# A change to a kernel

A Trainium2 kernel in Tile for eight cores. Each change is traced through the code before it is run; then its result is given, and at the end why.

## The inputs

From the reference program:

~~~python
kernel_name = 'mk_conv_seq_d1_conv_nhwc512_91566b'
~~~

The reference program's inputs, by name, type and shape, before any split over the cores:

~~~text
x: bfloat16 [8, 30, 30, 512]
L0_conv_w_q: bfloat16 [512, 512]
L0_conv_b_q: bfloat16 [512]
L0_conv_w_k: bfloat16 [512, 512]
L0_conv_b_k: bfloat16 [512]
L0_conv_w_v: bfloat16 [512, 512]
L0_conv_b_v: bfloat16 [512]
L0_conv_w_o: bfloat16 [512, 512]
L0_conv_b_o: bfloat16 [512]
L0_conv_dist_bias: bfloat16 [60, 8]
L0_conv_dir_bias: bfloat16 [16, 8]
L0_conv_ln1_g: bfloat16 [512]
L0_conv_ln1_b: bfloat16 [512]
L0_conv_w1: bfloat16 [512, 2048]
L0_conv_b1: bfloat16 [2048]
L0_conv_w2: bfloat16 [2048, 512]
L0_conv_b2: bfloat16 [512]
L0_conv_ln2_g: bfloat16 [512]
L0_conv_ln2_b: bfloat16 [512]
~~~

## The kernel

This version passes the check below.

~~~python
import numpy as np
import ml_dtypes
import concourse.bass as bass
import concourse.tile as tile
from concourse import mybir
from concourse.replica_groups import get_cc_xor_peer_info
BF = mybir.dt.bfloat16
F32 = mybir.dt.float32
AF = mybir.ActivationFunctionType
ALU = mybir.AluOpType
AX = mybir.AxisListType
G = 30
S = G * G
D = 512
NH = 8
DK = 64
FF = 2048
EPS = 1e-5
KT = 120
NKT = 8
SP = KT * NKT
BL = 450
OFF = (0, 128, 256, 322)
PITCH = 60
TR = 62
TN = TR * PITCH
ML = 43 * PITCH
QT = 90
MLQ = 30 * PITCH
BIAS_MAX = 8.0
INV_MIN, INV_MAX = 4e-31, 1.1e26
MW = 2592
GOOD = 2 * 128 * 64 + 2 * 76 * NH
def input_shard_spec():
    return {"x": (("core_a", "core_b", "hbm"), None, None, None)}
def _one_hot_bias_table(sign):
    a = np.arange(TR)[:, None]
    b = np.arange(PITCH)[None, :]
    dh = sign * (a - 29) + 0 * b
    dw = sign * (b - 29) + 0 * a
    dist = np.sqrt(dh.astype(np.float64) ** 2 + dw.astype(np.float64) ** 2)
    di = np.minimum(dist.astype(np.int64), 59)
    ang = np.arctan2(dh.astype(np.float64), dw.astype(np.float64)) + np.pi
    ri = (ang / (2.0 * np.pi) * 16.0).astype(np.int64) % 16
    ri = np.where((dh == 0) & (dw == 0), 0, ri)
    ok = (np.abs(dh) < G) & (np.abs(dw) < G)
    oh = np.zeros((76, TR, PITCH), np.float32)
    for i in range(TR):
        for j in range(PITCH):
            if ok[i, j]:
                oh[di[i, j], i, j] = 1.0
                oh[60 + ri[i, j], i, j] = 1.0
    return oh.reshape(76, TN).astype(ml_dtypes.bfloat16)
def kernel(tc, ins, outs):
    nc = tc.nc
    with (
        tc.sbuf_pool(name="const", bufs=1) as cp,
        tc.sbuf_pool(name="big", bufs=1) as bp,
        tc.sbuf_pool(name="lap", bufs=1) as lp,
        tc.sbuf_pool(name="lap2", bufs=1) as l2,
        tc.sbuf_pool(name="work", bufs=2) as wp,
        tc.sbuf_pool(name="small", bufs=4) as sp,
        tc.psum_pool(name="psS", bufs=3) as psS,
        tc.psum_pool(name="psM", bufs=1) as psM,
        tc.manual_schedule(engines={mybir.EngineType.PE, mybir.EngineType.SP}),
    ):
        _body(tc, nc, ins, outs, cp, bp, lp, l2, wp, sp, psS, psM)
def _body(tc, nc, ins, outs, cp, bp, lp, l2, wp, sp, psS, psM):
    x = ins["x"].rearrange("b h w d -> (b h w) d")
    out = outs[0].rearrange("b h w d -> b (h w) d")
    W = {k[len("L0_conv_"):]: v for k, v in ins.items() if k != "x"}
    onehot_d = nc.inline_tensor(_one_hot_bias_table(1), "bias_onehot")
    onehot_q_d = nc.inline_tensor(_one_hot_bias_table(-1), "bias_onehot_by_query")
    ident_d = nc.inline_tensor(np.eye(128, dtype=np.float32).astype(ml_dtypes.bfloat16), "ident128")
    tab_d = nc.dram_tensor("bias_exp_table", [NH, TN], BF)
    tabq_d = nc.dram_tensor("bias_table_by_query", [NH, TN], F32)
    ctx_d = nc.dram_tensor("ctx_rows", [S, D], BF)
    ident = cp.tile([128, 128], BF, name="ident")
    nc.scalar.dma_start(ident[:], ident_d[:])
    xs = lp.tile([KT, NKT, D], BF, name="xs", offset=0)
    for t in (0, 2, 4):
        nc.sync.dma_start(xs[:, t:t + 2, :], x[t * KT:(t + 2) * KT, :].rearrange("(t p) d -> p t d", p=KT))
    warm = cp.tile([128, 512], BF, name="warm")
    nc.vector.memset(warm[:], 0.0)
    def weight(pool, name, n, **kw):
        w = pool.tile([128, W[name].shape[0] // 128, n], BF, name="t_" + name, **kw)
        return w, W[name][:, :].rearrange("(k p) n -> p k n", p=128)
    wq, wq_d = weight(lp, "w_q", D, offset=24576)
    wk, wk_d = weight(lp, "w_k", D, offset=28672)
    wv, wv_d = weight(lp, "w_v", D, offset=32768)
    wo, wo_d = weight(bp, "w_o", D)
    w1, w1_d = weight(bp, "w1", FF)
    oh = lp.tile([76, TN], BF, name="oh", offset=8192)
    nc.scalar.dma_start(wq[:, :, 0:128], wq_d[:, :, 0:128])
    nc.gpsimd.dma_start(wk[:, :, 0:128], wk_d[:, :, 0:128])
    nc.sync.dma_start(oh[:], onehot_d[:])
    nc.sync.dma_start(xs[:, 6, :], x[6 * KT:7 * KT, :])
    nc.sync.dma_start(xs[0:60, 7, :], x[7 * KT:S, :])
    nc.sync.dma_start(wv[:], wv_d)
    tabs = cp.tile([76, NH], BF, name="tabs")
    def colvec(v):
        return v[:].rearrange("(n p) -> p n", p=128)
    casts = []
    def vec128(name, n, eng):
        raw = cp.tile([128, n], BF, name=name + "_r")
        eng.dma_start(raw[:], colvec(W[name]))
        v = cp.tile([128, n], F32, name=name + "_c")
        casts.append(lambda: nc.gpsimd.tensor_copy(v[:], raw[:]))
        return v
    def row128(name, eng):
        v = cp.tile([128, D], BF, name=name + "_b")
        h = W[name][:]
        eng.dma_start(v[:], bass.AP(h.tensor, h.offset, [[0, 128], [1, D]]))
        return v
    bqk = cp.tile([128, 2, 4], BF, name="bqk")
    nc.gpsimd.dma_start(bqk[:, 0, :], colvec(W["b_q"]))
    nc.gpsimd.dma_start(bqk[:, 1, :], colvec(W["b_k"]))
    nc.scalar.dma_start(tabs[0:60, :], W["dist_bias"][:, :])
    nc.scalar.dma_start(tabs[60:76, :], W["dir_bias"][:, :])
    bv = row128("b_v", nc.sync)
    nc.sync.dma_start(wq[:, :, 128:D], wq_d[:, :, 128:D])
    nc.sync.dma_start(wk[:, :, 128:D], wk_d[:, :, 128:D])
    bqs = cp.tile([128, 4], F32, name="bqs")
    bk = cp.tile([128, 4], F32, name="bk")
    KK = l2.tile([128, 4, SP], BF, name="KK", offset=0)
    Q = l2.tile([128, 4, S], BF, name="Q", offset=7680)
    VA = l2.tile([KT, NKT, NH, DK + 1], BF, name="VA", offset=14880)
    nc.vector.memset(KK[:, :, S:SP], 0.0)
    nc.gpsimd.memset(VA[:, 7, :, :], 0.0)
    nc.gpsimd.memset(VA[:, 0:7, :, DK:DK + 1], 1.0)
    nc.gpsimd.memset(VA[0:60, 7, :, DK:DK + 1], 1.0)
    eps = cp.tile([128, 1], F32, name="eps")
    nc.gpsimd.memset(eps[:], EPS)
    powm = cp.tile([128, 1], F32, name="powm")
    nc.gpsimd.memset(powm[:], -0.5)
    ones = cp.tile([KT, KT], F32, name="ones")
    nc.vector.memset(ones[:], -1.0 / KT)
    xT = lp.tile([128, 4, S], BF, name="xT", offset=36864)
    def keep_warm(n):
        ps = psS.tile([128, 2, 512], F32, name="ps_w", tag="s")
        for _ in range(n):
            nc.tensor.matmul(ps[:, 0, :], warm[:, 0:128], warm[:], start=True, stop=True)
    start = tc.manual_schedule(engines={mybir.EngineType.Activation, mybir.EngineType.DVE, mybir.EngineType.Pool})
    start.__enter__()
    keep_warm(5)
    def x_transposed(t):
        n = KT if t < 7 else 60
        if t % 4 < 2 or t > 3:
            ps = psM.tile([128, 4, 128], BF, name="ps_t", tag="mm" if t % 2 == 0 else "c")
        else:
            ps = psS.tile([128, 4, 128], BF, name="ps_t2", tag="s")
        for k in range(4):
            nc.tensor.transpose(ps[:, k, 0:n], xs[0:n, t, k * 128:(k + 1) * 128], ident[0:n, 0:n])
        dst, src = xT[:, :, t * KT:t * KT + n], ps[:, :, 0:n]
        nc.vector.tensor_copy(dst, src)
    nshift = cp.tile([KT, 4], F32, name="nshift")
    def proj_q(p, b):
        c = slice(b * BL, (b + 1) * BL)
        ps = psM.tile([128, 512], F32, name="ps_q", tag="mm")
        for k in range(4):
            nc.tensor.matmul(ps[:, 0:BL], wq[:, k, p * 128:(p + 1) * 128], xT[:, k, c], start=(k == 0), stop=(k == 3))
        with tc.high_priority():
            nc.vector.tensor_scalar(Q[:, p, c], ps[:, 0:BL], 0.125, bqs[:, p:p + 1], ALU.mult, ALU.add)
    def proj_k(p, b):
        c = slice(b * BL, (b + 1) * BL)
        if p == 0 and b == 0:
            ps = psS.tile([128, 512], F32, name="ps_k0", tag="s")
        else:
            ps = psM.tile([128, 512], F32, name="ps_k", tag="mm")
        for k in range(4):
            nc.tensor.matmul(ps[:, 0:BL], wk[:, k, p * 128:(p + 1) * 128], xT[:, k, c], start=(k == 0), stop=(k == 3))
        with tc.high_priority():
            nc.vector.tensor_scalar_add(KK[:, p, c], ps[:, 0:BL], bk[:, p:p + 1])
    top = {}
    def shift_max(p):
        top[p] = sp.tile([KT, 1], F32, name="cs", tag="cs")
        ps = psS.tile([128, 2, 512], F32, name="ps_e", tag="s")
        for e in range(2):
            r = slice(64 * e, 64 * e + 64)
            nc.tensor.matmul(ps[0:KT, e, 0:128], KK[r, p, KT:2 * KT], Q[r, p, 0:128], start=True, stop=True)
        with tc.high_priority():
            nc.vector.tensor_reduce(top[p][:], ps[0:KT, :, 0:128], AX.XY, ALU.max)
    def shift_mean(p):
        if p == 0:
            ps = psS.tile([128, 512], F32, name="ps_c0", tag="s")
        else:
            ps = psM.tile([128, 512], F32, name="ps_c", tag="c")
        nc.tensor.matmul(ps[0:KT, 0:1], ones[:], top[p][:], start=True, stop=True)
        with tc.high_priority():
            nc.vector.tensor_copy(nshift[:, p:p + 1], ps[0:KT, 0:1])
    def v_tiles(t, p, m=2):
        c = slice(p * 128, (p + 1) * 128)
        ps = psM.tile([128, 4, 128], F32, name="ps_v", tag="mm")
        for s in range(m):
            n = KT if t + s < 7 else 60
            for k in range(4):
                nc.tensor.matmul(ps[0:n, s, :], xT[:, k, (t + s) * KT:(t + s) * KT + n], wv[:, k, c],
                                 start=(k == 0), stop=(k == 3))
        b = bv[:, c]
        for n, w in ((KT, slice(0, m)),) if t + m < 8 else ((KT, slice(0, m - 1)), (60, slice(m - 1, m))):
            nt = w.stop - w.start
            nc.vector.tensor_tensor(VA[0:n, t + w.start:t + w.stop, 2 * p:2 * p + 2, 0:DK],
                                    ps[0:n, w, :].rearrange("p t (h d) -> p t h d", h=2),
                                    bass.AP(b.tensor, b.offset, [[b.ap[0][0], n], [0, nt], [DK, 2], [1, DK]]), ALU.add)
    te = lp.tile([NH, TN], BF, name="te", offset=16384)
    def bias_table(c):
        ps = psS.tile([128, 2, 512], F32, name="ps_b", tag="s")
        for s in range(2):
            o = (2 * c + s) * 465
            nc.tensor.matmul(ps[0:NH, s, 0:465], tabs[:], oh[:, o:o + 465], start=True, stop=True)
        nc.scalar.activation(te[:, 2 * c * 465:(2 * c + 2) * 465].rearrange("h (s n) -> h s n", s=2),
                             ps[0:NH, :, 0:465], AF.Exp)
    for t in range(4):
        x_transposed(t)
    nc.vector.tensor_scalar_mul(bqs[:], bqk[:, 0, :], 0.125)
    nc.vector.tensor_copy(bk[:], bqk[:, 1, :])
    proj_q(0, 0)
    proj_k(0, 0)
    x_transposed(4)
    x_transposed(5)
    shift_max(0)
    bias_table(0)
    bias_table(1)
    x_transposed(6)
    shift_mean(0)
    x_transposed(7)
    bias_table(2)
    bias_table(3)
    good = cp.tile([128, 4], F32, name="good")
    nc.gpsimd.memset(good[:], 0.0)
    junk = cp.tile([128, 64], BF, name="junk")
    def count_good(c, v, lim, op):
        np_, nf = v.shape
        nc.vector.tensor_scalar(junk[0:np_, 0:nf], v, lim, None, op, ALU.add, accum_out=good[0:np_, c:c + 1])
    count_good(0, tabs[:], -BIAS_MAX, ALU.is_ge)
    count_good(1, tabs[:], BIAS_MAX, ALU.is_le)
    nc.sync.dma_start(tab_d[:], te[:])
    th = tab_d[:]
    def bias_tile(p, b):
        m = l2.tile([KT, 2, MW], BF, name="M", tag="M", offset=23200, bufs=2)
        first = 15 * PITCH * (1 - b)
        for e in range(2):
            nc.sync.dma_start(m[:, e, 0:ML], bass.AP(th.tensor, th.offset + (2 * p + e) * TN + first,
                                                     [[PITCH, 4], [1, G], [1, ML]]))
        return m
    RL = cp.tile([128, 16, 4], F32, name="RL")
    last = {}
    def scores(n, t):
        p, b = units[n]
        ps = psS.tile([128, 2, 512], F32, name="ps_s", tag="s")
        for e in range(2):
            r = slice(64 * e, 64 * e + 64)
            nc.tensor.matmul(ps[0:KT, e, 0:BL], KK[r, p, t * KT:(t + 1) * KT], Q[r, p, b * BL:(b + 1) * BL],
                             start=True, stop=True)
        last["ps"] = ps
        return ps
    def weigh(n, t, ps, P, m):
        p, b = units[n]
        pv = P[:, :, t, :]
        nc.scalar.activation(pv, ps[0:KT, :, 0:BL], AF.Exp, bias=nshift[:, p:p + 1])
        o0 = (4 * t + 14) * PITCH + 29
        mv = bass.AP(m.tensor, m.offset + o0, [list(m.ap[0]), [MW, 2], [-PITCH, 15], [-1, G]])
        p4 = pv.rearrange("p e (a c) -> p e a c", c=G)
        eng = nc.gpsimd if t in ((1, 3, 5) if 0 < n < 6 else (1, 5) if n < 7 else ()) else nc.vector
        mults.append((n, lambda: eng.tensor_tensor(p4, p4, mv, ALU.mult)))
    mults = []
    def flush(keep=0):
        while len(mults) > keep:
            mults.pop(0)[1]()
    def group(n, g, P, m):
        pss = [scores(n, t) for t in (2 * g, 2 * g + 1)]
        for t, ps in zip((2 * g, 2 * g + 1), pss):
            weigh(n, t, ps, P, m)
    ctx = bp.tile([128, 8, D], BF, name="ctx")
    pend = []
    def drain(n_, pool=psM, tag="c"):
        for _ in range(n_):
            if not pend:
                return
            C, b, h, P, i = pend.pop(0)
            if C[0] is None:
                C[0] = pool.tile([128, 4, DK + 1], F32, name="C", tag=tag)
            o = OFF[i]
            c = C[0]
            for t in range(NKT):
                nc.tensor.matmul(c[:, i, :], P[:, h % 2, t, o:o + 128], VA[:, t, h, :], start=(t == 0), stop=(t == NKT - 1))
            if i == 3:
                r = RL[:, b * 8 + h, :]
                rb = bass.AP(r.tensor, r.offset, [list(r.ap[0]), list(r.ap[1]), [0, DK]])
                with tc.high_priority():
                    nc.vector.reciprocal(r, c[:, :, DK])
                    nc.vector.tensor_tensor(ctx[:, 4 * b:4 * b + 4, h * DK:(h + 1) * DK], c[:, :, 0:DK], rb, ALU.mult)
    def layer_norm_stats(y, act=False):
        st = sp.tile([128, 6], F32, name="st", tag="st")
        nc.vector.bn_stats(st[:], y)
        mv = sp.tile([128, 2], F32, name="mv", tag="mv")
        nc.vector.bn_aggr(mv[:], st[:])
        rs = sp.tile([128, 1], F32, name="rs", tag="rs")
        if act:
            nc.scalar.activation(rs[:], mv[:, 1:2], AF.Sqrt, bias=eps[:])
            nc.vector.reciprocal(rs[:], rs[:])
        else:
            nc.gpsimd.tensor_scalar_add(rs[:], mv[:, 1:2], EPS)
            nc.gpsimd.tensor_tensor(rs[:], rs[:], powm[:], ALU.pow)
        return mv, rs
    z1 = l2.tile([128, 8, D], BF, name="z1", offset=72736)
    res = l2.tile([128, 8, D], BF, name="res", offset=80928)
    aT = bp.tile([128, 4, S], BF, name="aT")
    xr = bp.tile([128, 8, D], BF, name="xr")
    cTs = [wp.tile([128, 4, 128], BF, name="cT%d" % i, bufs=1) for i in range(4)]
    def oproj_t(j, eng):
        ps = psM.tile([128, 2, 4, 128], BF, name="ps_ct", tag="mm" if j % 4 == 0 and j == 0 or j == 6 else "c")
        for e in range(2):
            for k in range(4):
                nc.tensor.transpose(ps[:, e, k, :], ctx[:, j + e, k * 128:(k + 1) * 128], ident[:])
        if eng is not None:
            for e in range(2):
                oproj_c(j, e, ps, eng)
        return ps
    def oproj_c(j, e, ps, eng):
        if eng is nc.vector:
            with tc.high_priority():
                nc.vector.tensor_copy(cTs[(j + e) % 4][:], ps[:, e, :, :])
        else:
            nc.scalar.activation(cTs[(j + e) % 4][:], ps[:, e, :, :], AF.Copy)
    def oproj_m(j, pool, tag, add=False):
        oproj_ln(j, oproj_mm(j, pool, tag, add))
    def oproj_mm(j, pool, tag, add=False):
        y = pool.tile([128, 512], F32, name="ps_o", tag=tag)
        if not add:
            nc.tensor.matmul(y[:], ident[:], xr[:, j, :], start=True, stop=False)
        for k in range(4):
            nc.tensor.matmul(y[:], cTs[j % 4][:, k, :], wo[:, k, :], start=(add and k == 0), stop=(k == 3))
        if add:
            ys = wp.tile([128, D], F32, name="y", tag="y")
            nc.vector.tensor_tensor(ys[:], y[:], xr[:, j, :], ALU.add)
            return ys
        return y
    def oproj_ln(j, y):
        with tc.high_priority():
            mv, rs = layer_norm_stats(y[:])
            nm = sp.tile([128, 1], F32, name="nmr", tag="nmr")
            nc.gpsimd.tensor_scalar(nm[:], mv[:, 0:1], rs[:], -1.0, ALU.mult, ALU.mult)
            nc.scalar.activation(z1[:, j, :], y[:], AF.Identity, bias=nm[:], scale=rs[:])
    def residual(b):
        for j in range(4 * b, 4 * b + 4):
            nc.vector.tensor_tensor(res[:, j, :], z1[:, j, :], vecs["g1r"][:], ALU.mult)
            nc.vector.tensor_tensor(res[:, j, :], res[:, j, :], vecs["b12"][:], ALU.add)
    def to_features(b, ks=range(4)):
        for k in ks:
            ps = psS.tile([128, 512], BF, name="ps_at", tag="s")
            for i, o in enumerate(OFF):
                nc.tensor.transpose(ps[:, o:o + 128], z1[:, 4 * b + i, k * 128:(k + 1) * 128], ident[:])
            if b == 0 and k % 2 == 0:
                nc.scalar.activation(aT[:, k, b * BL:(b + 1) * BL], ps[:, 0:BL], AF.Identity,
                                     bias=vecs["b1l"][:, k:k + 1], scale=vecs["g1"][:, k:k + 1])
            else:
                with tc.high_priority():
                    nc.vector.tensor_scalar(aT[:, k, b * BL:(b + 1) * BL], ps[:, 0:BL], vecs["g1"][:, k:k + 1],
                                            vecs["b1l"][:, k:k + 1], ALU.mult, ALU.add)
    def ffn1_mm(b, f, ps=None):
        if ps is None:
            ps = psS.tile([128, 2, 512], F32, name="ps_h", tag="s")
        for e in range(2):
            for k in range(4):
                nc.tensor.matmul(ps[:, e, 0:BL], w1[:, k, (f + e) * 128:(f + e + 1) * 128], aT[:, k, b * BL:(b + 1) * BL],
                                 start=(k == 0), stop=(k == 3))
        return ps
    def ffn1_act(hT, f, ps):
        for e in range(2):
            nc.scalar.activation(hT[:, f + e, :], ps[:, e, 0:BL], AF.Gelu, bias=vecs["bf1"][:, f + e:f + e + 1])
    def ffn1(b, hT, f):
        ffn1_act(hT, f, ffn1_mm(b, f))
    def ffn2(hT, j):
        o = OFF[j % 4]
        if j == 7:
            return ffn2_last(hT, j)
        ps = psM.tile([128, 512], F32, name="ps_f", tag="mm" if j % 2 else "c")
        for f in range(16):
            nc.tensor.matmul(ps[:], hT[:, f, o:o + 128], w2[:, f, :], start=(f == 0), stop=(f == 15))
        y = wp.tile([128, D], F32, name="y2", tag="y")
        nc.vector.tensor_tensor(y[:], ps[:], res[:, j, :], ALU.add)
        mv, rs = layer_norm_stats(y[:], act=j >= 4)
        nc.vector.scalar_tensor_tensor(y[:], y[:], mv[:, 0:1], vecs["g2r"][:], ALU.subtract, ALU.mult)
        fin = z1[:, j, :]
        nc.vector.scalar_tensor_tensor(fin, y[:], rs[:], vecs["b2l"][:], ALU.mult, ALU.add)
        return fin
    def ffn2_last(hT, j):
        o = OFF[j % 4]
        y = wp.tile([128, D], F32, name="y2", tag="y")
        st = sp.tile([128, 2, 6], F32, name="st2", tag="st2")
        for e in range(2):
            c = slice(256 * e, 256 * e + 256)
            ps = psS.tile([128, 256], F32, name="ps_l", tag="s")
            for f in range(16):
                nc.tensor.matmul(ps[:], hT[:, f, o:o + 128], w2[:, f, c], start=(f == 0), stop=(f == 15))
            nc.vector.tensor_tensor(y[:, c], ps[:], res[:, j, c], ALU.add)
            nc.vector.bn_stats(st[:, e, :], y[:, c])
        mv = sp.tile([128, 2], F32, name="mv", tag="mv")
        nc.vector.bn_aggr(mv[:], st[:])
        rs = sp.tile([128, 1], F32, name="rs", tag="rs")
        nc.scalar.activation(rs[:], mv[:, 1:2], AF.Sqrt, bias=eps[:])
        nc.vector.reciprocal(rs[:], rs[:])
        nc.vector.scalar_tensor_tensor(y[:], y[:], mv[:, 0:1], vecs["g2r"][:], ALU.subtract, ALU.mult)
        fin = z1[:, j, :]
        nc.vector.scalar_tensor_tensor(fin, y[:], rs[:], vecs["b2l"][:], ALU.mult, ALU.add)
        return fin
    vecs = {}
    def load_vecs():
        for k_, n in (("bo", "b_o"), ("g1r", "ln1_g"), ("b1r", "ln1_b"), ("b2", "b2"), ("g2r", "ln2_g"), ("b2l", "ln2_b")):
            vecs[k_] = row128(n, nc.sync)
        vecs["g1"] = vec128("ln1_g", 4, nc.sync)
        vecs["b1l"] = vec128("ln1_b", 4, nc.sync)
        vecs["bf1"] = vec128("b1", 16, nc.sync)
        vecs["b12"] = cp.tile([128, D], BF, name="b12")
        casts.append(lambda: nc.gpsimd.tensor_tensor(vecs["b12"][:], vecs["b1r"][:], vecs["b2"][:], ALU.add))
    def load_xr(b):
        nc.sync.dma_start(xr[:, 4 * b:4 * b + 3, :], x[b * BL:b * BL + 384, :].rearrange("(t p) d -> p t d", p=128))
        nc.sync.dma_start(xr[:, 4 * b + 3, :], x[b * BL + OFF[3]:b * BL + OFF[3] + 128, :])
    def add_bo(j):
        nc.gpsimd.tensor_tensor(xr[:, j, :], xr[:, j, :], vecs["bo"][:], ALU.add)
    LAG = {0: 9, 1: 9, 2: 9, 3: 9, 4: 6, 5: 4, 6: 5, 7: 3, 8: 3, 9: 4, 10: 4, 11: 3, 12: 2, 13: 1}
    units = [(p, b) for p in range(4) for b in range(2)]
    fill = {}
    def at(n, f, *a):
        fill.setdefault(n, []).append((f, a))
    for n, f, *a in (
            (0, proj_k, 0, 1), (1, v_tiles, 0, 0, 4), (2, proj_q, 0, 1), (3, v_tiles, 4, 0, 4),
            (4, proj_q, 1, 0), (5, proj_k, 1, 0), (6, shift_max, 1), (6, v_tiles, 0, 1, 4), (7, shift_mean, 1), (7, proj_k, 1, 1),
            (9, v_tiles, 4, 1), (10, proj_q, 1, 1), (11, v_tiles, 6, 1), (12, proj_q, 2, 0), (13, proj_k, 2, 0),
            (14, shift_max, 2), (14, v_tiles, 0, 2), (15, shift_mean, 2), (15, proj_k, 2, 1),
            (17, v_tiles, 2, 2), (18, proj_q, 2, 1), (19, v_tiles, 4, 2), (20, proj_q, 3, 0), (21, proj_k, 3, 0),
            (22, shift_max, 3), (22, v_tiles, 6, 2), (23, shift_mean, 3), (23, proj_k, 3, 1),
            (25, v_tiles, 0, 3), (26, proj_q, 3, 1), (27, v_tiles, 2, 3), (28, v_tiles, 4, 3), (29, v_tiles, 6, 3)):
        at((n, 1), f, *a)
    AV = {8: (4, 0), 9: (3, 0), 10: (1, 0), 11: (3, 0), 12: (1, 0), 13: (1, 0), 14: (3, 0),
          16: (4, 0), 17: (3, 0), 18: (1, 0), 19: (3, 0), 20: (1, 0), 21: (1, 0), 22: (3, 0),
          24: (4, 0), 25: (3, 0), 26: (1, 0), 27: (3, 0), 28: (1, 2), 29: (2, 0), 30: (0, 4)}
    w2 = None
    Ms = {}
    for n in range(2):
        Ms[n] = bias_tile(*units[n])
    load_vecs()
    for n, (p, b) in enumerate(units):
        if n not in Ms:
            Ms[n] = bias_tile(p, b)
        if n == 2:
            load_xr(0)
            load_xr(1)
        if n in (3, 4):
            for k in (2 * n - 6, 2 * n - 5):
                nc.sync.dma_start(w1[:, k, :], w1_d[:, k, :])
        if n == 5:
            nc.sync.dma_start(wo[:], wo_d)
        if n == 7:
            w2, w2_d = weight(lp, "w2", D, offset=24576)
        P = l2.tile([KT, 2, NKT, BL], BF, name="P%d" % (n % 3), tag="P%d" % (n % 3), offset=43936 + 14400 * (n % 3), bufs=1)
        for g in range(4 if n < 7 else 3):
            group(n, g, P, Ms[n][:])
            before, behind = AV.get(4 * n + g, (0, 0))
            drain(before)
            for f, a in fill.pop((4 * n + g, 1), ()):
                f(*a)
            drain(behind)
            flush(LAG.get(4 * n + g, 0))
            if casts and 4 * n + g == 10:
                for f in casts:
                    f()
            for j in {15: (0,), 19: (1,), 23: (2,), 25: (3,), 27: (4,), 28: (5, 6), 29: (7,)}.get(4 * n + g, ()):
                add_bo(j)
            if n == 7 and g == 0:
                nc.sync.dma_start(w2[:], w2_d)
        for e in range(2):
            C = [None]
            pend.extend((C, b, 2 * p + e, P, i) for i in range(4))
    halves = cp.tile([128, 2], F32, name="halves")
    nc.gpsimd.memset(halves[:], 0.0)
    for e in range(2):
        nc.gpsimd.memset(halves[64 * e:64 * e + 64, e:e + 1], 1.0)
    one1 = cp.tile([128, 1], F32, name="one1")
    nc.gpsimd.memset(one1[:], 1.0)
    gl = sp.tile([1, 1], F32, name="gl")
    h0 = lp.tile([128, 16, BL], BF, name="hT0", offset=0)
    s6 = scores(7, 6)
    drain(4)
    s7 = scores(7, 7)
    t0 = oproj_t(0, None)
    t2 = oproj_t(2, None)
    for e in range(2):
        oproj_c(0, e, t0, nc.vector)
    weigh(7, 6, s6, P, Ms[7][:])
    flush()
    oproj_c(2, 0, t2, nc.vector)
    weigh(7, 7, s7, P, Ms[7][:])
    flush()
    oproj_c(2, 1, t2, nc.vector)
    nc.scalar.activation(gl[:], last["ps"][0:1, 0, 0:1], AF.Gelu)
    for j in range(3):
        oproj_m(j, psS, "s")
    drain(4)
    drain(4, psM, "mm")
    oproj_m(3, psS, "s")
    t4 = oproj_t(4, nc.vector)
    t6 = oproj_t(6, nc.scalar)
    m4 = oproj_mm(4, psM, "c")
    to_features(0)
    m5 = oproj_mm(5, psM, "mm")
    rl_all = RL[:].rearrange("p a b -> p (a b)")
    count_good(2, rl_all, INV_MIN, ALU.is_ge)
    count_good(3, rl_all, INV_MAX, ALU.is_le)
    def exact_attention():
        ohq = lp.tile([76, TN], BF, name="ohq", offset=14432)
        nc.sync.dma_start(ohq[:], onehot_q_d[:])
        tq = l2.tile([NH, TN], F32, name="tq", offset=43936)
        for c in range(4):
            ps = psS.tile([128, 2, 512], F32, name="ps_bq", tag="s")
            for s in range(2):
                o = (2 * c + s) * 465
                nc.tensor.matmul(ps[0:NH, s, 0:465], tabs[:], ohq[:, o:o + 465], start=True, stop=True)
            nc.vector.tensor_copy(tq[:, 2 * c * 465:(2 * c + 2) * 465].rearrange("h (s n) -> h s n", s=2),
                                  ps[0:NH, :, 0:465])
        nc.sync.dma_start(tabq_d[:], tq[:])
        tqh = tabq_d[:]
        with tc.For_i(0, 4) as pair, tc.For_i(0, 2) as odd, tc.For_i(0, S // QT) as t:
            mq = l2.tile([QT, MLQ], F32, name="mq", offset=23200)
            sc = l2.tile([QT, S], F32, name="sc", offset=30400)
            pr = l2.tile([QT, S], BF, name="pr", offset=34016)
            pT = l2.tile([KT, NKT, QT], BF, name="pT", offset=35840)
            cf = l2.tile([QT, DK], BF, name="cf", offset=37280)
            kh = l2.tile([128, S], BF, name="kh", offset=37440)
            qh = l2.tile([128, QT], BF, name="qh", offset=39264)
            qm = l2.tile([128, QT], BF, name="qm", offset=39456)
            vh = l2.tile([KT, NKT, DK + 1], BF, name="vh", offset=39680)
            hm = l2.tile([128, 1], F32, name="hm", offset=40736)
            h = pair * 2 + odd
            nc.sync.dma_start(mq[:], bass.AP(tqh.tensor, tqh.offset + h * TN + t * (3 * PITCH),
                                             [[PITCH, 3], [1, G], [1, MLQ]]))
            nc.sync.dma_start(kh[:], KK[:, bass.ds(pair, 1), 0:S].rearrange("p o s -> p (o s)"))
            nc.sync.dma_start(qh[:], Q[:, bass.ds(pair, 1), bass.ds(t * QT, QT)].rearrange("p o s -> p (o s)"))
            nc.sync.dma_start(hm[:], halves[:, bass.ds(odd, 1)])
            nc.vector.tensor_scalar(qm[:], qh[:], hm[:], None, ALU.mult)
            nc.sync.dma_start(vh[:], VA[:, :, bass.ds(h, 1), :].rearrange("p t o d -> p t (o d)"))
            ps = psS.tile([128, 2, 512], F32, name="ps_x", tag="s")
            for s in range(2):
                nc.tensor.matmul(ps[0:QT, s, 0:BL], qm[:], kh[:, s * BL:(s + 1) * BL], start=True, stop=True)
            m = mq[:]
            for s in range(2):
                o0 = (29 - 15 * s) * PITCH + 29
                mv = bass.AP(m.tensor, m.offset + o0, [list(m.ap[0]), [-PITCH, 15], [-1, G]])
                nc.vector.tensor_tensor(sc[:, s * BL:(s + 1) * BL].rearrange("p (a c) -> p a c", c=G),
                                        ps[0:QT, s, 0:BL].rearrange("p (a c) -> p a c", c=G), mv, ALU.add)
            nm = sp.tile([QT, 1], F32, name="nm", tag="nm")
            nc.vector.tensor_reduce(nm[:], sc[:], AX.X, ALU.max, negate=True)
            nc.scalar.activation(pr[:], sc[:], AF.Exp, bias=nm[:])
            pt = psM.tile([128, NKT, 128], BF, name="ps_p", tag="mm")
            for c in range(NKT):
                w = KT if c < 7 else 60
                nc.tensor.transpose(pt[0:w, c, 0:QT], pr[:, c * KT:c * KT + w], ident[0:QT, 0:QT])
            nc.vector.tensor_copy(pT[:, 0:7, :], pt[0:KT, 0:7, 0:QT])
            nc.vector.tensor_copy(pT[0:60, 7, :], pt[0:60, 7, 0:QT])
            av = psM.tile([128, DK + 1], F32, name="ps_av", tag="c")
            for c in range(NKT):
                w = KT if c < 7 else 60
                nc.tensor.matmul(av[0:QT, :], pT[0:w, c, :], vh[0:w, c, :], start=(c == 0), stop=(c == NKT - 1))
            rl = sp.tile([QT, 1], F32, name="rlx", tag="rlx")
            nc.vector.reciprocal(rl[:], av[0:QT, DK:DK + 1])
            nc.vector.tensor_scalar(cf[:], av[0:QT, 0:DK], rl[:], None, ALU.mult)
            nc.sync.dma_start(ctx_d[bass.ds(t * QT, QT), bass.ds(h * DK, DK)], cf[:])
        for b in range(2):
            for i, o in enumerate(OFF):
                nc.sync.dma_start(ctx[:, 4 * b + i, :], ctx_d[b * BL + o:b * BL + o + 128, :])
    ps = psS.tile([128, 512], F32, name="ps_g", tag="s")
    nc.tensor.matmul(ps[0:1, 0:4], one1[:], good[:], start=True, stop=True)
    cnt = cp.tile([1, 1], F32, name="cnt")
    nc.vector.tensor_reduce(cnt[:], ps[0:1, 0:4], AX.X, ALU.add)
    cnti = cp.tile([1, 1], mybir.dt.int32, name="cnti")
    nc.vector.tensor_copy(cnti[:], cnt[:])
    oproj_ln(4, m4)
    oproj_ln(5, m5)
    start.__exit__(None, None, None)
    ffn1(0, h0, 0)
    ph = ffn1_mm(0, 2)
    ET = mybir.EngineType
    safe = nc.values_load(cnti[0:1, 0:1], engines=[ET.PE, ET.Activation, ET.DVE, ET.SP, ET.Pool])
    with tc.If(safe < GOOD, preferred_fallthrough_block=True):
        exact_attention()
        for j in range(0, 4, 2):
            oproj_t(j, nc.vector)
            oproj_m(j, psS, "s")
            oproj_m(j + 1, psS, "s")
        oproj_t(4, nc.vector)
        oproj_t(6, nc.vector)
        oproj_m(4, psM, "c")
        oproj_m(5, psM, "mm")
        to_features(0)
        ffn1(0, h0, 0)
        ffn1_mm(0, 2, ph)
    ffn1_act(h0, 2, ph)
    land = l2.tile([128, 8, 7, D], BF, name="land", offset=0)
    h1 = l2.tile([128, 16, BL], BF, name="hT1", offset=57344)
    with tc.collective(replica_groups=[list(range(8))], shared_outs=[land[:]], sems=8) as cc:
        def send(j, fin):
            lo = 62 if j % 4 == 3 else 0
            r0 = (j // 4) * BL + OFF[j % 4]
            total = sum(bin(get_cc_xor_peer_info(r, r).peer_dma_mask).count("1") for r in range(1, 8))
            for arm in tc.SwitchCoreId([ET.Pool, ET.SP], n=128):
                rank = arm.logical % 8
                if rank:
                    to = get_cc_xor_peer_info(arm.logical, rank, node_id_4=arm.node_id_4)
                    cc.remote_dma(land[lo:128, j, rank - 1, :], fin[lo:128, :], remote_sem=cc.sems[j], pid=to.peer_pid,
                                  routing_id=to.peer_routing_id, dma_engine_mask=to.peer_dma_mask)
                else:
                    cc.wait_entry_barrier(synchronizes=[land[:, j, :, :]])
                    cc.wait_inc(cc.sems[j], total, acquire=[land[:, j, :, :]])
                    nc.sync.dma_start(out[1:8, r0 + lo:r0 + 128, :].rearrange("r p d -> p r d"), land[lo:128, j, :, :])
        def own_rows(j):
            lo = 62 if j % 4 == 3 else 0
            r0 = (j // 4) * BL + OFF[j % 4]
            nc.scalar.dma_start(out[0, r0 + lo:r0 + 128, :], z1[lo:128, j, :])
        oproj_m(6, psM, "c", True)
        ffn1(0, h0, 4)
        oproj_m(7, psM, "mm", True)
        ffn1(0, h0, 6)
        for f in range(8, 16, 2):
            ffn1(0, h0, f)
        residual(0)
        for i in range(4):
            send(i, ffn2(h0, i))
            if i == 0:
                residual(1)
            if i < 2:
                to_features(1, (2 * i, 2 * i + 1))
        for f in range(0, 16, 2):
            ffn1(1, h1, f)
        for i in range(4):
            fin = ffn2(h1, i + 4)
            own_rows(i)
            send(4 + i, fin)
        for i in range(4):
            own_rows(4 + i)
~~~

## The check

Each version is built for the chip and then run in the instruction-level simulator with its race detector on. The run must end, and the outputs must be finite and agree with the reference within bounds. A version can fail by a data race, a semaphore race, a deadlock, NaN or inf, wrong values, a read of memory that it has not written, or a refusal by the build. The simulator fills memory that was never written with NaN and refuses most reads of bytes that still belong to an earlier tile. Tile gives a tile its slot at its first write; tiles of one tag take their slots in the order in which the code first writes them, while other ready work may be reordered; a deadlock over slots is found when the kernel is built. The race detector takes semaphore waits and drains, with what follows from them, as order. Queue order serves between TensorE's matmuls and transposes, except in the row-tile case below; on another engine it does not order a compute instruction's write after an earlier compute instruction's read, whatever the distance. It also counts as data races, when nothing orders them, two engines on one PSUM bank and 32-partition quadrant, reads included; two matmuls from different row tiles of one tiling mode into one bank and quadrant; and two Pool instructions in which different Q7 cores both read or both write the same 16 partitions, the cores being counted from each operand's start partition. A wait on an engine's compute instruction covers its earlier compute instructions. Most reads of SBUF or PSUM bytes last written under another tensor's name are refused, padding included.

## Change 1, to the kernel above

~~~diff
--- before.py
+++ after.py
@@ -143,6 +143,8 @@
     start = tc.manual_schedule(engines={mybir.EngineType.Activation, mybir.EngineType.DVE, mybir.EngineType.Pool})
     start.__enter__()
     keep_warm(5)
+    gl = sp.tile([1, 1], F32, name="gl")
+    nc.scalar.activation(gl[:], warm[0:1, 0:1], AF.Exp)
     def x_transposed(t):
         n = KT if t < 7 else 60
         if t % 4 < 2 or t > 3:
@@ -308,8 +310,8 @@
     aT = bp.tile([128, 4, S], BF, name="aT")
     xr = bp.tile([128, 8, D], BF, name="xr")
     cTs = [wp.tile([128, 4, 128], BF, name="cT%d" % i, bufs=1) for i in range(4)]
-    def oproj_t(j, eng):
-        ps = psM.tile([128, 2, 4, 128], BF, name="ps_ct", tag="mm" if j % 4 == 0 and j == 0 or j == 6 else "c")
+    def oproj_t(j, eng, pool=psM, tag="c"):
+        ps = pool.tile([128, 2, 4, 128], BF, name="ps_ct", tag=tag)
         for e in range(2):
             for k in range(4):
                 nc.tensor.transpose(ps[:, e, k, :], ctx[:, j + e, k * 128:(k + 1) * 128], ident[:])
@@ -325,8 +327,8 @@
             nc.scalar.activation(cTs[(j + e) % 4][:], ps[:, e, :, :], AF.Copy)
     def oproj_m(j, pool, tag, add=False):
         oproj_ln(j, oproj_mm(j, pool, tag, add))
-    def oproj_mm(j, pool, tag, add=False):
-        y = pool.tile([128, 512], F32, name="ps_o", tag=tag)
+    def oproj_mm(j, pool, tag, add=False, out=None):
+        y = pool.tile([128, 512], F32, name="ps_o", tag=tag) if out is None else out
         if not add:
             nc.tensor.matmul(y[:], ident[:], xr[:, j, :], start=True, stop=False)
         for k in range(4):
@@ -337,11 +339,14 @@
             return ys
         return y
     def oproj_ln(j, y):
-        with tc.high_priority():
-            mv, rs = layer_norm_stats(y[:])
-            nm = sp.tile([128, 1], F32, name="nmr", tag="nmr")
-            nc.gpsimd.tensor_scalar(nm[:], mv[:, 0:1], rs[:], -1.0, ALU.mult, ALU.mult)
-            nc.scalar.activation(z1[:, j, :], y[:], AF.Identity, bias=nm[:], scale=rs[:])
+        oproj_apply(j, y, *oproj_stats(y))
+    def oproj_stats(y):
+        mv, rs = layer_norm_stats(y[:])
+        nm = sp.tile([128, 1], F32, name="nmr", tag="nmr")
+        nc.gpsimd.tensor_scalar(nm[:], mv[:, 0:1], rs[:], -1.0, ALU.mult, ALU.mult)
+        return nm, rs
+    def oproj_apply(j, y, nm, rs):
+        nc.scalar.activation(z1[:, j, :], y[:], AF.Identity, bias=nm[:], scale=rs[:])
     def residual(b):
         for j in range(4 * b, 4 * b + 4):
             nc.vector.tensor_tensor(res[:, j, :], z1[:, j, :], vecs["g1r"][:], ALU.mult)
@@ -431,11 +436,11 @@
             (14, shift_max, 2), (14, v_tiles, 0, 2), (15, shift_mean, 2), (15, proj_k, 2, 1),
             (17, v_tiles, 2, 2), (18, proj_q, 2, 1), (19, v_tiles, 4, 2), (20, proj_q, 3, 0), (21, proj_k, 3, 0),
             (22, shift_max, 3), (22, v_tiles, 6, 2), (23, shift_mean, 3), (23, proj_k, 3, 1),
-            (25, v_tiles, 0, 3), (26, proj_q, 3, 1), (27, v_tiles, 2, 3), (28, v_tiles, 4, 3), (29, v_tiles, 6, 3)):
+            (25, v_tiles, 0, 3), (26, proj_q, 3, 1), (27, v_tiles, 2, 3), (28, v_tiles, 4, 3, 4)):
         at((n, 1), f, *a)
     AV = {8: (4, 0), 9: (3, 0), 10: (1, 0), 11: (3, 0), 12: (1, 0), 13: (1, 0), 14: (3, 0),
           16: (4, 0), 17: (3, 0), 18: (1, 0), 19: (3, 0), 20: (1, 0), 21: (1, 0), 22: (3, 0),
-          24: (4, 0), 25: (3, 0), 26: (1, 0), 27: (3, 0), 28: (1, 2), 29: (2, 0), 30: (0, 4)}
+          24: (4, 0), 25: (3, 0), 26: (1, 0), 27: (3, 0), 28: (1, 0), 29: (4, 0), 30: (4, 0)}
     w2 = None
     Ms = {}
     for n in range(2):
@@ -479,13 +484,12 @@
         nc.gpsimd.memset(halves[64 * e:64 * e + 64, e:e + 1], 1.0)
     one1 = cp.tile([128, 1], F32, name="one1")
     nc.gpsimd.memset(one1[:], 1.0)
-    gl = sp.tile([1, 1], F32, name="gl")
     h0 = lp.tile([128, 16, BL], BF, name="hT0", offset=0)
     s6 = scores(7, 6)
-    drain(4)
+    drain(4, psM, "mm")
     s7 = scores(7, 7)
     t0 = oproj_t(0, None)
-    t2 = oproj_t(2, None)
+    t2 = oproj_t(2, None, psM, "mm")
     for e in range(2):
         oproj_c(0, e, t0, nc.vector)
     weigh(7, 6, s6, P, Ms[7][:])
@@ -499,9 +503,15 @@
         oproj_m(j, psS, "s")
     drain(4)
     drain(4, psM, "mm")
-    oproj_m(3, psS, "s")
-    t4 = oproj_t(4, nc.vector)
-    t6 = oproj_t(6, nc.scalar)
+    m3 = oproj_mm(3, psS, "s")
+    t4 = oproj_t(4, None, psS, "s")
+    t6 = oproj_t(6, None, psS, "s")
+    a3 = oproj_stats(m3)
+    for e in range(2):
+        oproj_c(4, e, t4, nc.vector)
+    for e in range(2):
+        oproj_c(6, e, t6, nc.scalar)
+    oproj_apply(3, m3, *a3)
     m4 = oproj_mm(4, psM, "c")
     to_features(0)
     m5 = oproj_mm(5, psM, "mm")
@@ -552,13 +562,13 @@
             nm = sp.tile([QT, 1], F32, name="nm", tag="nm")
             nc.vector.tensor_reduce(nm[:], sc[:], AX.X, ALU.max, negate=True)
             nc.scalar.activation(pr[:], sc[:], AF.Exp, bias=nm[:])
-            pt = psM.tile([128, NKT, 128], BF, name="ps_p", tag="mm")
+            pt = psS.tile([128, NKT, 128], BF, name="ps_p", tag="s")
             for c in range(NKT):
                 w = KT if c < 7 else 60
                 nc.tensor.transpose(pt[0:w, c, 0:QT], pr[:, c * KT:c * KT + w], ident[0:QT, 0:QT])
             nc.vector.tensor_copy(pT[:, 0:7, :], pt[0:KT, 0:7, 0:QT])
             nc.vector.tensor_copy(pT[0:60, 7, :], pt[0:60, 7, 0:QT])
-            av = psM.tile([128, DK + 1], F32, name="ps_av", tag="c")
+            av = psS.tile([128, DK + 1], F32, name="ps_av", tag="s")
             for c in range(NKT):
                 w = KT if c < 7 else 60
                 nc.tensor.matmul(av[0:QT, :], pT[0:w, c, :], vh[0:w, c, :], start=(c == 0), stop=(c == NKT - 1))
@@ -575,27 +585,29 @@
     nc.vector.tensor_reduce(cnt[:], ps[0:1, 0:4], AX.X, ALU.add)
     cnti = cp.tile([1, 1], mybir.dt.int32, name="cnti")
     nc.vector.tensor_copy(cnti[:], cnt[:])
-    oproj_ln(4, m4)
-    oproj_ln(5, m5)
     start.__exit__(None, None, None)
-    ffn1(0, h0, 0)
-    ph = ffn1_mm(0, 2)
+    ph0 = ffn1_mm(0, 0)
+    ph2 = ffn1_mm(0, 2)
     ET = mybir.EngineType
     safe = nc.values_load(cnti[0:1, 0:1], engines=[ET.PE, ET.Activation, ET.DVE, ET.SP, ET.Pool])
     with tc.If(safe < GOOD, preferred_fallthrough_block=True):
         exact_attention()
         for j in range(0, 4, 2):
-            oproj_t(j, nc.vector)
+            oproj_t(j, nc.vector, psS, "s")
             oproj_m(j, psS, "s")
             oproj_m(j + 1, psS, "s")
-        oproj_t(4, nc.vector)
-        oproj_t(6, nc.vector)
-        oproj_m(4, psM, "c")
-        oproj_m(5, psM, "mm")
+        oproj_t(4, nc.vector, psS, "s")
+        oproj_t(6, nc.vector, psS, "s")
         to_features(0)
-        ffn1(0, h0, 0)
-        ffn1_mm(0, 2, ph)
-    ffn1_act(h0, 2, ph)
+        oproj_mm(4, psM, "c", out=m4)
+        oproj_mm(5, psM, "mm", out=m5)
+        ffn1_mm(0, 0, ph0)
+        ffn1_mm(0, 2, ph2)
+        nc.scalar.activation(gl[:], eps[0:1, :], AF.Gelu)
+    ffn1_act(h0, 0, ph0)
+    ffn1_act(h0, 2, ph2)
+    oproj_ln(4, m4)
+    oproj_ln(5, m5)
     land = l2.tile([128, 8, 7, D], BF, name="land", offset=0)
     h1 = l2.tile([128, 16, BL], BF, name="hT1", offset=57344)
     with tc.collective(replica_groups=[list(range(8))], shared_outs=[land[:]], sems=8) as cc:
~~~

### Trace

1. The hunks, in order.
 - `gl` moves to the prologue, with an Exp of `warm[0:1, 0:1]` on ScalarE.
 - `oproj_t` takes `pool, tag`, by default psM "c".
 - `oproj_mm` takes `out=`.
 - `oproj_ln` splits into `oproj_stats` and `oproj_apply`, without `high_priority`.
 - `v_tiles(4,3)` at 28 becomes m=4, and `v_tiles(6,3)` at 29 goes.
 - AV at 28, 29, 30 becomes (1,0), (4,0), (4,0).
 - The tail drain goes to tag "mm", t0 to "c", t2 to "mm".
 - m3, t4 and t6 hold psS tiles; apply 3 comes after the copies.
 - `ps_p` and `ps_av` move to psS "s".
 - LN 4 and 5 move below the If, so m4 ("c") and m5 ("mm") live across it, as do ph0 and ph2 (psS). The If body is rewritten and gains a Gelu into `gl`.

2. PSUM space. psS is 3 slots of `[128, 2, 512]` F32, 4 KiB or two banks each, so 6 banks. psM has "mm" and "c", one bank each. The total is 8 as before. `ps_ct` is 2*4*128*2 = 2048 bytes, `ps_p` 8*128*2 = 2048, `ps_av` 260: all fit a psS slot and none raises the maximum.

3. First Exp. `warm` is written by `nc.vector.memset(warm[:], 0.0)` before it. Operand and result are [1,1] in SBUF. `gl` keeps one allocation through the later Gelu writes, which Tile orders as tracked accesses. Nothing unwritten is read.

4. `v_tiles(4,3,4)`. With t+m = 8 the bias adds split into (120, slice(0,3)) and (60, slice(3,4)). Partitions 60..119 of s=3 are not read. The tile is 4*128*4 = 2048 bytes, one bank. Each `start=(k == 0)` clears bits for the bank, but the earlier s groups are already complete, so no partial sum is lost. The call `v_tiles(4,0,4)` has the same shape. It reads wv and xT; the w2 DMA that overlays them is traced after this fill, so the reads now all precede the overlay.

5. Drain counts. At index 24 `pend` holds units 4 and 5: 16 items. 24 to 27 take 4+3+1+3 = 11, leaving 5; unit 6 adds 8, giving 13. At 28 one goes (12), closing the first head of unit 5. At 29 four go (8), the last head of unit 5. At 30 four go (4), head 6 of unit 6. Unit 7 adds 8 (12). `drain(4, psM, "mm")` takes head 7 of unit 6; the two later drains take unit 7. The end is 0, and every C is whole. Are VA and P ready? Head 6 at 30 needs VA p=3, written at 25, 27 and 28. Unit 6 multiplies are flushed at 27, where LAG has no entry. Both are ready.

6. Tail slots. "c": C of 30, then t0, then `drain(4)`, then m4. "mm": v_tiles at 28, C of head 7, t2, the second drain, m5. The release of C(30) and C(head 7) is their `tensor_tensor` on VectorE, traced before `oproj_c(0, ...)`. t0 reads ctx rows 0 and 1 and needs those two heads. t2 waits on the mm normalise, already queued on VectorE before anything that waits for t2. t0 is freed by `oproj_c(0, e)`, t2 by `oproj_c(2, 1)`; both precede the next drains.

7. psS in the tail: scores t4 A, t5 B, s6 C, s7 A (after the Exp of t4), m0 B, m1 C, m2 A (after the `gl` Gelu reads s7). Then m3, t4, t6 take the three slots as applies 0, 1, 2 free them. Can the late apply 3 lock up? PE order is m3, t4, t6, m4, `to_features`. VectorE has stats 3 then copies 4 and 5; ScalarE copies 6 and 7 then apply 3. m4 needs cTs[0] from the VectorE copy, and that needs only t4. `to_features` gets slots from t4 and t6 and waits for apply 3, which needs no later PE instruction. No cycle.

8. cTs. t4 overwrites cTs[0] and [1], read by m0 and m1; t6 overwrites [2] and [3], read by m2 and m3. All four matmul groups precede the copies in the code, so the tracked write-after-read waits refer to earlier PE work.

9. psS inside the If. `ps_g` is freed by `tensor_reduce`. ph0 and ph2 hold two slots to the end, leaving one. Is one enough? `ps_bq` is copied out each trip. In the loop, `ps_x` ends at the two adds, `ps_p` at the two pT copies, `ps_av` at the `cf` multiply; each next first write depends on those results anyway. For trip 0, a middle trip and the last (t=9), one slot serves in turn. Then `oproj_t(0)` frees at its copies, `oproj_m(0)` at apply, `oproj_m(1)` likewise; t=4, t=6 and the four `to_features` tiles follow singly. No two must be live together.

10. psM inside the If. m4 and m5 hold "c" and "mm". Any remaining psM allocation would block forever. `oproj_t` calls pass `psS, "s"`; `oproj_mm(4, psM, "c", out=m4)` skips allocation by `if out is None else out`; attention uses psS. None remains.

11. Recomputed values. In the branch `oproj_t(4)` and `oproj_t(6)` refill all cTs, then m4 and m5 restart with `start=True`, and ph0 and ph2 restart after `to_features(0)`. The untaken path keeps the originals. LN 4 and 5, after the branch, read the right m4 and m5 either way. The restart clears has_written bits in its own bank, as the Trainium skill's PSUM page states, so old sums are not added. `gl` from `eps[0:1, :]` is [1,1] with written input.

12. SBUF overlays. h0 now has its first write after the If: lp 0..14400. `ohq` starts at 14432. z1 and res lie over P2 (72736..87136); its last reader is unit 5, drained at 29, and z1's first write comes after. `tq` covers 43936..58816, over P0 and P1, whose drains are all before the If.

13. After the If. `oproj_m(6, psM, "c", True)` waits for apply 4 and `oproj_m(7, psM, "mm", True)` for apply 5; neither apply needs PE work beyond m4 and m5. Without manual order on ScalarE, VectorE and Pool, could a small tag reverse? st, mv, rs and nmr have 4 buffers and are first written in code order, each chain independent of later ones. z1 rows 4 and 5 are read by `residual(1)` and `to_features(1)` only, after LN 5.

14. Weighing. No semaphore, collective or transfer changed. The riskiest new arrangement is the single free psS slot in the branch with both psM banks held; `oproj_mm`'s `out` test and the moved `ps_p` and `ps_av` close it. The forecast is a pass, with a slot deadlock at build the leading alternative.

Verdict before the run: it passes the check (chance of passing: 84 in 100).

### Result

The version deadlocked.

~~~text
concourse.bass_interp.DeadlockException: Deadlock detected!
Tile ps_x_1760 (needed by I-1708, BassTileLoopBlock from kernel.py::534) is waiting for a slot of tag 's' of pool 'psS' (bufs=3); only 2 of that tag's slots are held (by ps_h_1662, ps_h_1671), but this control-flow block can't start until as many are free as its body uses.
If the tiles on a line above must be live at the same time, raise bufs= for their tag or give some of them another tag.
Core 0, ins I-1792, InstDMACopy from kernel.py::581 deadlocked waiting for instruction I-1791, InstDMACopy from kernel.py::578 to complete in instruction I-1792
Core 0, ins I-1792, InstDMACopy from kernel.py::581 deadlocked waiting for instruction I-1708, BassTileLoopBlock from kernel.py::534 to start in instruction I-1792
Core 0, ins I-1793, InstDMACopy from kernel.py::581 deadlocked waiting for instruction I-1791, InstDMACopy from kernel.py::578 to complete in instruction I-1793
Core 0, ins I-1793, InstDMACopy from kernel.py::581 deadlocked waiting for instruction I-1792, InstDMACopy from kernel.py::581 to start in instruction I-1793
Core 0, ins I-1794, InstDMACopy from kernel.py::581 deadlocked waiting for instruction I-1793, InstDMACopy from kernel.py::581 to start in instruction I-1794
Core 0, ins I-1796, InstDMACopy from kernel.py::581 deadlocked waiting for instruction I-1795, InstDMACopy 
~~~

## Trying a fix

The message says that the loop block I-1708 needs a slot of psS tag "s" for `ps_x_1760`: of three slots, `ps_h_1662` and `ps_h_1671` hold two, and the block starts only when as many are free as its body uses. The held tiles are `ph0` and `ph2`, so one is free. The body now names `ps_x`, `ps_p` and `ps_av` under "s", likely three slots and certainly more than one. Before, only `ps_x` was there. Step 9 counted tiles live in turn, which is not the rule for a loop. Moving `ps_p` and `ps_av` to psS set the fault off; psM is held by `m4` and `m5`, so moving them back would block too. A repair can leave one "s" tile in the body: `ps_x` has two banks and serves all three phases. The printed message is cut; its lines at 581 are DMAs waiting behind the loop.

~~~diff
--- before.py
+++ after.py
@@ -563,11 +563,11 @@
             nc.vector.tensor_reduce(nm[:], sc[:], AX.X, ALU.max, negate=True)
             nc.scalar.activation(pr[:], sc[:], AF.Exp, bias=nm[:])
-            pt = psS.tile([128, NKT, 128], BF, name="ps_p", tag="s")
             for c in range(NKT):
                 w = KT if c < 7 else 60
-                nc.tensor.transpose(pt[0:w, c, 0:QT], pr[:, c * KT:c * KT + w], ident[0:QT, 0:QT])
-            nc.vector.tensor_copy(pT[:, 0:7, :], pt[0:KT, 0:7, 0:QT])
-            nc.vector.tensor_copy(pT[0:60, 7, :], pt[0:60, 7, 0:QT])
-            av = psS.tile([128, DK + 1], F32, name="ps_av", tag="s")
+                o = (c % 4) * 128
+                nc.tensor.matmul(ps[0:w, c // 4, o:o + QT], pr[:, c * KT:c * KT + w], ident[0:QT, 0:QT],
+                                 start=True, stop=True)
+                nc.vector.tensor_copy(pT[0:w, c, :], ps[0:w, c // 4, o:o + QT])
+            av = ps[:, 0, 0:DK + 1]
             for c in range(NKT):
                 w = KT if c < 7 else 60
~~~

The loop body now has one "s" tile and one slot is free. Four chunks of 128 fp32 columns fill each bank of `ps_x`. A matmul against the identity gives the same bf16 values in fp32, so the copy into `pT` is exact. Each reuse follows tracked reads by VectorE. The remaining risk is a slot demand of the enclosing If, or a fault behind the loop that this deadlock hid; the straight-line branch tiles need one slot at a time. Chance of passing: 77 in 100.

The patched version passed the check.

The run confirms that the build and the check pass with one psS tile in the loop body; it was not run on a chip. The patch cures the fault for the check and keeps `m4`, `m5`, `ph0` and `ph2` live across the If. It gives up the separate tiles, and the copies into `pT` now alternate with the matmuls that fill a bank. "likely three slots" was a guess, since no count is printed. The fallback branch's numbers were tested only if the check's inputs take it.

## Why change 1 failed

The rule that decides the case is the message's own: a control-flow block "can't start until as many are free as its body uses". What protected these lines before the change was the spread over tags. The loop body took one tile each of psS "s", psM "mm" and psM "c". Only `ph` was held across the If, and the layer norms of `m4` and `m5` came before it, so each tag had a free slot when the loop was reached.

On a chip. The build stops while the instructions are being ordered, so no program exists and nothing reaches a chip.

The trace in hindsight. Step 9 went wrong. It counted the one free slot correctly, then took it to serve the loop's three tiles "in turn", ending "No two must be live together". That is true of the data dependences, but it is not what the loop block waits for. Outside the loop, reuse in turn holds: in the patched version, `ps_bq`, the `ps_ct` and `ps_o` tiles of the branch and `ps_at` share the one slot that `ph0` and `ph2` leave. The printed code showed the change in the body's tags and in the tiles held; that a block reserves in this way is stated by the message rather than by the kernel. Step 10 looked only for psM allocations, and step 14 named the right place but closed it with the moves of `ps_p` and `ps_av`, which set the fault off. Step 13 says that rows 4 and 5 of `z1` are read by `residual(1)` and `to_features(1)` only. That holds for the values that layer norms 4 and 5 write; after `ffn2` rewrites the rows, `send` and `own_rows` read them as well. Nothing turns on that here.

To carry over. When tiles are kept live across a Tile loop, or a tile inside one changes tag, compare the slots the loop's body uses of each tag with the slots left free at its start; do not count on reuse in turn inside the loop body to lower that need to one.
